# A change to a kernel

A Trainium2 kernel in raw Bass. Each change is traced through the code before it is run; then its result is given, and at the end why.

## The inputs

The reference program's inputs, by name, type and shape:

~~~text
x: float32 [8, 256, 256]
ctx_1024: float32 [8, 256, 256]
fside_Bx1xSxS2_0: float32 [8, 1, 256, 256]
L0_attn_in_proj_w: float32 [256, 1288]
L0_attn_conv_weight: float32 [768, 1, 4]
L0_attn_conv_bias: float32 [768]
L0_attn_dt_bias: float32 [8]
L0_attn_A_log: float32 [8]
L0_attn_D_param: float32 [8]
L0_attn_norm_weight: float32 [512]
L0_attn_out_proj_w: float32 [512, 256]
L0_xattn_Wq: float32 [1024, 256]
L0_xattn_Wk: float32 [1024, 256]
L0_xattn_Wv: float32 [1024, 256]
L0_xattn_Wo: float32 [256, 1024]
L0_ffn_g1: float32 [256]
L0_ffn_g2: float32 [256]
L0_ffn_wq: float32 [256, 256]
L0_ffn_wk: float32 [256, 64]
L0_ffn_wv: float32 [256, 64]
L0_ffn_wo: float32 [256, 256]
L0_ffn_gate: float32 [256, 4]
L0_ffn_w1: float32 [4, 256, 768]
L0_ffn_w2: float32 [4, 768, 256]
L0_ffn_w3: float32 [4, 256, 768]
~~~

## The kernel

This version passes the check below. Parts that the changes do not touch are left out, as marked.

~~~python
from contextlib import ExitStack
import numpy as np
import concourse.bass as bass
from concourse import mybir
F32 = mybir.dt.float32
I32 = mybir.dt.int32
FR = mybir.dt.float32r
ALU = mybir.AluOpType
ACT = mybir.ActivationFunctionType
AX_X = mybir.AxisListType.X
P = 128
B, S, D = 8, 256, 256
# ... lines 13 to 17 left out
QT = S // P
# ... lines 19 to 23 left out
XH, XD = 16, 64
XI = XH * XD
ET = XI // P
AH, AKV, AD = 16, 4, 16
# ... lines 28 to 41 left out
SW = SLOTS + SLOTS % 2
# ... lines 43 to 61 left out
def semaphores(nc, ctx, stage, names):
    return {n: ctx.enter_context(nc.semaphore(f"{stage}_{n}")) for n in names.split()}
# ... lines 64 to 133 left out
def part_low(dve, out, psum, high, scale=None):
    return dve.scalar_tensor_tensor(out=out, in0=psum, scalar=1.0 if scale is None else scale,
                                    in1=high.bitcast(F32), op0=ALU.mult, op1=ALU.subtract)
# ... lines 137 to 143 left out
def load_weights(nc, ctx, I, W, RAWS, K, XN, ps, stored):
# ... lines 145 to 150 left out
    with ExitStack() as own:
# ... lines 152 to 155 left out
        high, low = W["win"]
# ... lines 157 to 172 left out
        def _(act):
# ... lines 174 to 177 left out
            act.activation(high[:, :, CONV], raw[:, :, CONV], ACT.Copy).then_inc(s["win_high"], 1)
            act.wait_ge(s["win_gate_in"], 16)
            act.activation(high[:, :, GATE], raw[:, :, GATE], ACT.Copy).then_inc(s["win_high"], 1)
            act.wait_ge(s["const_in"], 16)
            act.activation(K["identr"][:], K["const"][:, C_ID:C_ID + P], ACT.Copy).then_inc(s["identity_rounded"], 1)
            act.wait_ge(s["small_in"], 144)
            act.activation(K["alog"][:], K["alog"][:], ACT.Exp).then_inc(s["alog_exp"], 1)
            for k in range(KD):
                act.wait_ge(s["x_turned"], k + 1)
                part_high(act, K["uh"][:, k, :], ps[k][:]).then_inc(s["x_high"], 1)
        @block.vector
        def _(dve):
# ... lines 190 to 192 left out
            for i, cols in enumerate((CONV, GATE)):
                dve.wait_ge(s["win_high"], i + 1)
                dve.tensor_tensor(low[:, :, cols], raw[:, :, cols], high[:, :, cols].bitcast(F32),
                                  ALU.subtract).then_inc(s["win_low"], 1)
            for k in range(KD):
                dve.wait_ge(s["x_high"], k + 1)
                part_low(dve, K["ul"][:, k, :], ps[k][:], K["uh"][:, k, :]).then_inc(s["x_low"], 1)
# ... lines 200 to 206 left out
def project_values(pe, bank, n, context, W):
    t, half = n // 2, n % 2
    for k in range(KD):
        ins = split_matmul(pe, bank[:], [x[:, k, t * P:(t + 1) * P] for x in context],
                           [w[:, k, half * 512:(half + 1) * 512] for w in W["wv"]], k == 0, k == KD - 1)
    return ins
def gate_logits(pe, bank, K, W, ready):
    (hh, hl), gate = K["h"], W["gate"]
    for t in range(GT):
        for k in range(KD):
            ins = split_matmul(pe, bank[:, t * NE:(t + 1) * NE], [x[:, k, t * P:(t + 1) * P] for x in (hh, hl)],
# ... lines 218 to 220 left out
def project_dt(pe, bank, K, W):
    for k in range(KD):
        ins = split_matmul(pe, bank[0:NH, :], [w[:, k, PROJ - NH:PROJ] for w in W["win"]],
                           (K["uh"][:, k, :], K["ul"][:, k, :]), k == 0, k == KD - 1)
    return ins
def project_conv(pe, bank, n, K, W):
    w0 = DI + ORDER[n] * P
    for k in range(KD):
        ins = split_matmul(pe, bank[:], [w[:, k, w0:w0 + P] for w in W["win"]],
                           (K["uh"][:, k, :], K["ul"][:, k, :]), k == 0, k == KD - 1)
    return ins
def project_gate(pe, bank, t, K, W):
    for k in range(KD):
        ins = split_matmul(pe, bank[:], (K["uh"][:, k, t * P:(t + 1) * P], K["ul"][:, k, t * P:(t + 1) * P]),
                           [w[:, k, 0:DI] for w in W["win"]], k == 0, k == KD - 1)
    return ins
def stage_mamba(nc, ctx, g, I, W, RAWS, K, XN, XG, CX, ps, s, w, last):
    with ExitStack() as own:
        def sb(name, shape, dt=F32):
            return own.enter_context(nc.sbuf_tensor(f"a_{name}{g}", shape, dt))
# ... lines 241 to 259 left out
        J, T, DB, YO, SM = ps[0:2], ps[2:4], ps[4:6], ps[6], ps[7]
# ... lines 261 to 263 left out
        upto, after = K["const"][:, C_UPTO:C_UPTO + P], K["const"][:, C_AFTER:C_AFTER + P]
        AHEAD = 2 if g else 0
# ... lines 266 to 310 left out
        def _(pe):
# ... lines 312 to 322 left out
            for n in range(AHEAD, CT):
# ... lines 324 to 326 left out
                if g:
                    if n == AHEAD:
                        gate_logits(pe, T[1], K, W, s["logits_ready"])
                elif n == 0:
                    turn_dt()
                elif n <= GT:
                    project_gate(pe, ZB[n - 1], n - 1, K, W).then_inc(s["z_projected"], 1)
            def front(t):
# ... lines 335 to 361 left out
                for i, bank in enumerate(DB):
                    if t:
                        pe.wait_ge(s["decays_exp"], 2 * t - 1 + i)
                    elif i == 0:
                        pe.wait_ge(s["z_gated"], GT)
                    ins = pe.matmul(bank[:], after, av[:, t % 2, i * HH:(i + 1) * HH, :], start=True, stop=True)
# ... lines 368 to 395 left out
            def project(t):
# ... lines 397 to 399 left out
                for k in range(XT):
                    ins = split_matmul(pe, OUT[t][:, 0:D], (yh[:, t, k, :], yl[:, t, k, :]),
# ... lines 402 to 419 left out
            for n in range(4):
                ins = project_values(pe, ps[n], n, [x[:].rearrange("p (k n) -> p k n", k=KD) for x in K["context"]], W)
# ... lines 422 to 424 left out
        def _(act):
            if g == 0:
                act.wait_ge(s["dt_projected"], 1)
            act.activation(dtf, SM[0:NH, :], ACT.Copy).then_inc(s["dt_copied"], 1)
            def masks(t):
# ... lines 430 to 432 left out
                for h in range(NH):
                    ins = act.activation(av[:, t % 2, h, :], upto, ACT.Copy, scale=a[:, t, h:h + 1])
                ins.then_inc(s["decays_masked"], 1)
            for n in range(CT + 1):
                if n < CT:
                    f = ORDER[n]
                    if n >= AHEAD:
                        act.wait_ge(s["conv_projected"], n + 1 - AHEAD)
# ... lines 441 to 444 left out
                if g and n == CT:
                    act.wait_ge(s["logits_ready"], 1)
                    act.activation(K["logits"][:, (g - 1) * GT:g * GT, :], T[1][:, 0:GT * NE].rearrange("p (t e) -> p t e", e=NE),
                                   ACT.Copy).then_inc(s["logits_copied"], 1)
# ... lines 449 to 454 left out
                if 2 <= n < GT + 2:
                    t = n - 2
                    if t >= AHEAD:
                        act.wait_ge(s["z_projected"], t + 1 - AHEAD)
                    act.activation(zg[:, t, :], ZB[t][:], ACT.Silu).then_inc(s["z_gated"], 1)
            def high(t):
                act.wait_ge(s["y_turned"], t + 1)
                part_high(act, yh[:, t].rearrange("p k n -> p (k n)"), T[t % 2][:]).then_inc(s["y_high"], 1)
# ... lines 463 to 467 left out
            def split_high(i):
                n, k = SPLIT[i]
                act.wait_ge(*((w["wout_scaled"], 1) if n == "wout" else (w[f"{n}_in"], 16)))
                act.activation(piece_of(W[n][0], n, k, SIZE[n]), piece_of(RAWS[n], n, k, SIZE[n]),
                               ACT.Copy).then_inc(w["mamba_high"], 1)
            for t in range(GT):
                if t >= 2:
                    act.wait_ge(s["y_product"], t - 1)
                for j, bank in enumerate(DB):
                    act.wait_ge(s["decay_sums_half"], 2 * t + j + 1)
                    act.activation(lm[:, t % 2, j * HH:(j + 1) * HH, :], bank[:], ACT.Exp).then_inc(s["decays_exp"], 1)
# ... lines 479 to 484 left out
                if t >= 2:
                    squares(t - 2)
                    high(t - 2)
            squares(GT - 2)
            high(GT - 2)
            act.wait_ge(s["next_ctx"], 16)
            act.wait_ge(s["y_product"], GT)
            act.activation(context_high[:], CX[0][:].rearrange("p k n -> p (k n)"), ACT.Copy).then_inc(s["context_high"], 1)
            squares(GT - 1)
            high(GT - 1)
        @block.vector
        def _(dve):
            ch = Chain(dve, s["chain"])
            def convolve(n):
# ... lines 499 to 502 left out
                for k in range(1, TAPS):
                    if k > 1:
                        ch.sync()
                    ins = dve.scalar_tensor_tensor(out=out[:, :, k:], in0=src[:, :, 0:S - k],
# ... lines 507 to 529 left out
            def heads(ap):
                return ap.rearrange("p (h d) -> p h d", h=NH)
            def wide(ap):
                return ap.unsqueeze(2).to_broadcast([P, NH, HD])
            def front(t):
# ... lines 535 to 544 left out
                dve.tensor_tensor(heads(xd[:, t % 2, :]), heads(T[t % 2][:]), wide(dt[:, t, :]), ALU.mult).then_inc(s["x_times_dt"], 1)
            def decays(t):
# ... lines 547 to 549 left out
                if t % QT:
# ... lines 551 to 554 left out
                    dve.tensor_tensor(heads(xdd[:]), heads(xd[:, (t - 1) % 2, :]), wide(dec[:, t - 1, :]),
                                      ALU.mult).then_inc(s["x_decayed"], 1)
            def mid(t):
# ... lines 558 to 562 left out
                if t % QT:
                    dve.wait_ge(s["state_product"], t // QT + 1)
                    dve.wait_ge(s["chunk_decays_exp"], t + 1)
                    dve.tensor_tensor(heads(yo), heads(YO[:]), wide(dec[:, t, :]), ALU.mult).then_inc(s["state_part"], 1)
# ... lines 567 to 571 left out
            def low(t):
                dve.wait_ge(s["y_high"], t + 1)
                part_low(dve, yl[:, t].rearrange("p k n -> p (k n)"), T[t % 2][:],
                         yh[:, t].rearrange("p k n -> p (k n)")).then_inc(s["y_low"], 1)
            for i in range(GT + 1):
                if i < GT:
                    if i == 0:
                        if g == 0:
                            dve.wait_ge(w["wout_in"], 16)
                            dve.tensor_tensor(RAWS["wout"][:], RAWS["wout"][:],
                                              K["nw"][:].unsqueeze(2).to_broadcast([P, XT, D]),
# ... lines 583 to 592 left out
                if i >= 2:
                    low(i - 2)
            dve.wait_ge(s["y_squares"], GT)
            inverse_root(dve, ch, rs[:], ss[:], DI * SSM_EPS, (nt[:, 0], nt[:, 1], nt[:, 2]))
            low(GT - 1)
            for t in range(GT):
                dve.wait_ge(s["out_projected"], t + 1)
                dve.scalar_tensor_tensor(out=XG[:, t, :], in0=OUT[t][:, 0:D], scalar=rs[:, t:t + 1],
# ... lines 601 to 609 left out
def stage_cross(nc, ctx, g, W, RAWS, K, XN, XG, CX, KL, ps, s, w, last):
    with ExitStack() as own:
        def sb(name, shape, dt=F32):
            return own.enter_context(nc.sbuf_tensor(f"b_{name}{g}", shape, dt))
# ... lines 614 to 619 left out
        c = [e[:].rearrange("p (k n) -> p k n", k=KD) for e in (eh, el)]
        qst, kst = sb("qst", [P, 2, 2, GN], FR), sb("kst", [P, 2, 2, GN], FR)
        ql, kh, kl = sb("ql", [P, GN], FR), sb("kh", [P, GN], FR), sb("kl", [P, GN], FR)
        klst = KL
        va = sb("va", [P, GT, XH, XD])
        AHEAD, PB = 3, 4
        pp = sb("pp", [P, PB, QT, S])
# ... lines 627 to 638 stand in the diff
        def heads(part, j):
            if j < ET // 2:
                return first_heads[:, part, j, :]
            if j < ET // 2 + KD:
# ... lines 643 to 649 stand in the diff
            if n % 4 == 1 and n // 4 + 2 < ET:
                return n // 4 + 2, 0
            if n % 4 == 3 and n // 4 + 3 < ET:
                return n // 4 + 3, 1
            return None
        def tokens(b, qt):
            return slice((b * QT + qt) * P, (b * QT + qt + 1) * P)
# ... lines 657 to 661 left out
        def _(sp):
            clear(sp, last)
            for j in range(ET):
# ... lines 665 to 667 left out
                for hp in range(2):
                    for rows in own_rows:
                        sp.dma_start(kst[rows, j % 2, hp, :].bitcast(F32),
                                     kh[own_rows[hp], :].bitcast(F32)).then_inc(MK[j % 2], 16)
                sp.wait_ge(s["k_low"], j + 1)
                for hp in range(2):
                    for rows in own_rows:
                        sp.dma_start(klst[j % 2][rows, hp, :].bitcast(F32),
                                     kl[own_rows[hp], :].bitcast(F32)).then_inc(ML[j % 2], 16)
                sp.wait_ge(s["q_low"], j + 1)
                for hp in range(2):
                    sp.dma_start(qst[own_rows[1 - hp], j % 2, hp, :].bitcast(F32),
                                 ql[own_rows[hp], :].bitcast(F32)).then_inc(MQ[j % 2], 16)
        @block.gpsimd
        def _(pool):
            def normalise(n):
                pool.wait_ge(s["sums_inverted"], n + 1)
                pool.tensor_tensor(pp[:, n % PB], pp[:, n % PB], rc[:, n % PB].unsqueeze(2).to_broadcast([P, QT, S]),
                                   ALU.mult).then_inc(s["probs_normalised"], 1)
            for n in range(NHD):
                normalise(n)
                if n % 4 == 3 and n // 4 < len(SPLIT):
                    i = n // 4
                    name, k = SPLIT[i]
                    pool.wait_ge(w["cross_high"], i + 1)
                    pool.tensor_tensor(piece_of(W[name][1], name, k, SIZE[name]), piece_of(RAWS[name], name, k, SIZE[name]),
                                       piece_of(W[name][0], name, k, SIZE[name]).bitcast(F32),
                                       ALU.subtract).then_inc(w["cross_low"], 1)
# ... lines 696 to 710 stand in the diff
                                       [a[:, k, :] for a in x], k == 0, k == KD - 1)
                ins.then_inc(s["qk_projected"], 1)
            def scores(n):
                u, hp = n // 2, n % 2
                j, b = u // 2, u % 2
                if b == 0 and hp == 0:
                    pe.wait_ge(MQ[j % 2], 32 * (j // 2 + 1))
                    pe.wait_ge(MK[j % 2], 64 * (j // 2 + 1))
                    pe.wait_ge(ML[j % 2], 64 * (j // 2 + 1))
                if n >= 3:
                    pe.wait_ge(s["scores_masked"], 2 * (n - 2))
                for qt in range(QT):
                    out = S3[n % 3][:, qt * S:(qt + 1) * S]
                    pe.matmul(out, qst[:, j % 2, hp, tokens(b, qt)], klst[j % 2][:, hp, b * S:(b + 1) * S],
                              start=True, stop=False)
                    ins = pe.matmul(out, qst[:, j % 2, hp, tokens(b, qt)], kst[:, j % 2, hp, b * S:(b + 1) * S],
                                    start=False, stop=True)
                ins.then_inc(s["scores_ready"], 1)
            def turn(n):
# ... lines 730 to 732 left out
                else:
                    pe.wait_ge((s["q_low"], s["k_low"])[n], 2)
                for kt in range(QT):
                    for qt in range(QT):
                        ins = pe.transpose(T2[n % 2][:, kt * S + qt * P:kt * S + (qt + 1) * P],
                                           pp[:, n % PB, qt, kt * P:(kt + 1) * P], ident)
                ins.then_inc(s["probs_turned"], 1)
            def values(u):
                j, b = u // 2, u % 2
                for hp in range(2):
                    pe.wait_ge(PT[hp], u + 1)
                if u >= 2:
# ... lines 745 to 762 stand in the diff
                if k == ET - 1:
                    ins.then_inc(s["out_projected"], 1)
            for t in range(GT):
                for k in range(KD):
                    ins = pe.transpose(T2[k][:, t * P:(t + 1) * P], XN[:, t, k * P:(k + 1) * P], ident)
            ins.then_inc(s["x_turned"], 1)
            project(0, 1)
# ... lines 770 to 777 left out
            pe.wait_ge(s["v_placed_by_scalar"], NV - 2)
            pe.wait_ge(s["v_placed_by_vector"], 2)
            project(2, 1)
            for n in range(AHEAD):
                scores(n)
            for n in range(NHD + 1):
                if n + AHEAD < NHD:
                    scores(n + AHEAD)
                if n == NHD:
# ... lines 787 to 790 left out
                if n < NHD:
                    turn(n)
                if next_projection(n):
                    project(*next_projection(n))
                if 24 <= n < 31:
                    project_out(0, n - 24)
                if NHD - 2 <= n < NHD:
                    project_out(1, 2 * (n - NHD + 2))
                    project_out(1, 2 * (n - NHD + 2) + 1)
            project_out(1, 6)
            project_out(0, 7)
            project_out(1, 7)
# ... lines 803 to 809 stand in the diff
                               ACT.Copy).then_inc(s["v_placed_by_scalar"], 1)
            def place(j, which):
                act.wait_ge(s["qk_projected"], projected(j, which))
                if which == 0:
                    if j >= 2:
                        act.wait_ge(s["scores_ready"], 4 * (j - 1))
                    for hp, r in enumerate(own_rows):
                        ins = act.activation(qst[r, j % 2, hp, :], bank_of(j, which)[r, :], ACT.Copy)
                    ins.then_inc(s["q_high"], 1)
                else:
                    if j:
                        act.wait_ge(MK[(j - 1) % 2], 64 * ((j - 1) // 2 + 1))
                        act.wait_ge(s["k_low"], j)
                    act.activation(kh[:], bank_of(j, which)[:], ACT.Copy).then_inc(s["k_high"], 1)
            def high(u):
                j, b = u // 2, u % 2
# ... lines 826 to 832 stand in the diff
                    act.wait_ge(s["values_ready"], n // 2)
                act.activation(pt[:, 0, :], T2[0][:], ACT.Copy).then_inc(s["probs_placed_by_scalar"], 1)
            place_v(0)
            act.wait_ge(s["x_turned"], 1)
            for k in range(KD):
                part_high(act, uh[:, k, :], T2[k][:]).then_inc(s["x_high"], 1)
            place(0, 1)
# ... lines 840 to 843 left out
            place_v(4)
            place_v(6)
            place(1, 0)
            place(1, 1)
            for n in range(NHD + AHEAD + 2):
                if n < NHD:
                    for qt in range(QT):
                        act.wait_ge(s["scores_masked"], 2 * n + qt + 1)
                        act.activation(pp[:, n % PB, qt, :], pp[:, n % PB, qt, :], ACT.Exp, bias=nm[:, n % PB, qt:qt + 1],
                                       scale=-1.0, accum_out=sums[:, n % PB, qt:qt + 1]).then_inc(s["probs_exp"], 1)
                if n == 1:
                    place(2, 1)
                if n >= AHEAD and n - AHEAD < NHD and (n - AHEAD) % 2 == 0:
                    place_probs(n - AHEAD)
                if n >= AHEAD and next_projection(n - AHEAD):
                    place(*next_projection(n - AHEAD))
                if n % 4 == 3 and n // 4 < len(SPLIT):
                    i = n // 4
                    name, k = SPLIT[i]
                    act.wait_ge(w[f"{name}_in"], 16)
                    act.activation(piece_of(W[name][0], name, k, SIZE[name]), piece_of(RAWS[name], name, k, SIZE[name]),
                                   ACT.Copy).then_inc(w["cross_high"], 1)
                if n >= 6 and n % 2 == 0:
                    high((n - 6) // 2)
        @block.vector
# ... lines 869 to 875 stand in the diff
            def masked(n):
                b = n // 2 % 2
                dve.wait_ge(s["scores_ready"], n + 1)
                if n >= PB:
                    dve.wait_ge(s["probs_turned"], n - PB + 1)
                for qt in range(QT):
                    dve.tensor_tensor_reduce(out=pp[:, n % PB, qt, :], in0=S3[n % 3][:, qt * S:(qt + 1) * S],
                                             in1=mask[:, b * QT + qt, :], scale=-1.0, scalar=3e38, op0=ALU.add,
                                             op1=ALU.min, accum_out=nm[:, n % PB, qt:qt + 1]).then_inc(s["scores_masked"], 1)
            def invert(n):
                dve.wait_ge(s["probs_exp"], 2 * (n + 1))
                dve.reciprocal(rc[:, n % PB], sums[:, n % PB]).then_inc(s["sums_inverted"], 1)
            def place(n):
                dve.wait_ge(s["probs_turned"], n + 1)
                if n >= 2:
                    dve.wait_ge(s["values_ready"], n // 2)
                dve.tensor_copy(pt[:, 1, :], T2[1][:]).then_inc(s["probs_placed_by_vector"], 1)
# ... lines 893 to 899 stand in the diff
                    dve.wait_ge(s["q_high"], j + 1)
                    if j:
                        dve.wait_ge(MQ[(j - 1) % 2], 32 * ((j - 1) // 2 + 1))
                    for hp, r in enumerate(own_rows):
                        ins = part_low(dve, ql[r, :], bank_of(j, which)[r, :], qst[r, j % 2, hp, :])
                    ins.then_inc(s["q_low"], 1)
                else:
                    dve.wait_ge(s["k_high"], j + 1)
                    if j:
                        dve.wait_ge(ML[(j - 1) % 2], 64 * ((j - 1) // 2 + 1))
                    part_low(dve, kl[:], bank_of(j, which)[:], kh[:]).then_inc(s["k_low"], 1)
            for k in range(KD):
                dve.wait_ge(s["x_high"], k + 1)
                part_low(dve, ul[:, k, :], T2[k][:], uh[:, k, :]).then_inc(s["x_low"], 1)
            place_low(0, 1)
            place_low(0, 0)
            place_v(5)
            place_v(7)
            place_low(1, 0)
            place_low(1, 1)
            for n in range(NHD + AHEAD + 2):
                if n < NHD:
                    masked(n)
                if 1 <= n <= NHD:
# ... lines 924 to 933 stand in the diff
                dve.wait_ge(s["out_projected"], t // QT + 1)
                dve.tensor_tensor(XG[:, t, :], XG[:, t, :], RB[t], ALU.add).then_inc(s["residual_added"], 1)
                dve.wait_ge(s["residual_added"], t + 1)
                moments(dve, ch, XG[:, t, :], st[:, t, :], mv[:, t, :])
            for t in range(GT):
                add(t)
            ch.sync()
def stage_attention(nc, ctx, g, I, W, K, XN, XG, RAW, rows_of, ps, s, weights_in, last):
    weights, at_rows, at_out = rows_of
    with ExitStack() as own:
        def sb(name, shape, dt=F32):
            return own.enter_context(nc.sbuf_tensor(f"c_{name}{g}", shape, dt))
# ... lines 946 to 948 left out
        xr = sb("xr", [P, GT, D])
# ... lines 950 to 956 left out
        ln = sb("ln", [P, GT, D])
        sq, ss, rs = sb("sq", [P, D]), sb("ss", [P, GT]), sb("rs", [P, GT])
# ... lines 959 to 978 left out
        BB, SB, TB, OB = ps[0], ps[1:4], ps[4:6], ps[6:8]
        RB = (*SB, OB[0])
        NHD = 2 * AH
        PER = 2 * REP
        NEXT = (NHD - 10, NHD - 6)
        block = own.enter_context(nc.Block())
        FIRST = 2
        KB, QB, VB = TB, (OB[0], BB), (OB[1], OB[1])
# ... lines 987 to 992 left out
        def rows(r):
            return K["const"][:, C_ROW + r:C_ROW + r + 1]
        def half(t, hf):
            return t[:, :, hf * 2 * P:(hf + 1) * 2 * P]
        def turned(bank):
            return bank[:].rearrange("p (k n) -> p k n", k=KD)
# ... lines 999 to 1016 left out
        def _(pool):
# ... lines 1018 to 1026 left out
            for hf in range(2):
                pool.wait_ge(s["first_q_placed"], hf + 1)
                for r in range(FIRST, REP):
                    pool.tensor_scalar(qv[:, 0, r, cols(hf)], first_q(hf), rows(r), None,
                                       ALU.mult).then_inc(s["q_masked"], 1)
            for m in range(1, AKV):
# ... lines 1033 to 1035 left out
                for r in range(REP):
                    pool.tensor_scalar(qv[:, m % 2, r, :], qb, rows(r), None,
                                       ALU.mult).then_inc(s["q_masked"], 1)
        @block.tensor
        def _(pe):
            keep_busy(pe, OB[1], K, 16)
            transposes_in(pe, xr, ident, TB, KD, s["y_normed"], s["y_turned"])
            keep_busy(pe, OB[1], K, 10)
            pe.wait_ge(s["y_low"], KD)
            for t in range(GT):
                for k in range(KD):
                    ins = split_matmul(pe, ps[t][:, 0:AQKV], (uh[:, k, t * P:(t + 1) * P], ul[:, k, t * P:(t + 1) * P]),
# ... lines 1048 to 1059 left out
            def repeat_first(hf):
# ... lines 1061 to 1063 left out
                for part in range(2):
                    ins = pe.matmul(VB[hf][:, part * QT * P:(part + 1) * QT * P],
# ... lines 1066 to 1081 left out
            def scores(n):
# ... lines 1083 to 1097 left out
                else:
                    pe.wait_ge(s["scores_masked"], 2 * (n - 2))
                for qt in range(QT):
                    at, w = (b * QT + qt) * P, (qt + 1) * P
                    for part in range(2):
                        ins = pe.matmul(SB[n % 3][:, qt * P:qt * P + w], qv[:, m % 2, r, at:at + P],
                                        kv[:, m % 2, part, b * S:b * S + w], start=part == 0, stop=part == 1)
# ... lines 1105 to 1112 left out
            def values(n):
                u, hp = n // 2, n % 2
                b = where(n)[1]
                pe.wait_ge((s["probs_placed_by_scalar"], s["probs_placed_by_vector"])[n % 2], n // 2 + 1)
                if hp == 0 and u >= 2:
                    pe.wait_ge(s["heads_normalised"], u - 1)
                for qt, i, kt in ((0, 0, 0), (1, 1, 0), (1, 2, 1)):
                    at = (hp * QT + qt) * AKV * AVW
                    ins = pe.matmul(OB[u % 2][:, at:at + AKV * AVW], pt[:, n % 4, i * P:(i + 1) * P],
                                    v[:, b * QT + kt].rearrange("p a b -> p (a b)"), start=kt == 0, stop=kt == qt)
                ins.then_inc(s["values_ready"], 1)
            def turn_half(hf, src, bank, done):
                for k in range(KD):
                    for t in range(QT):
                        ins = pe.transpose(bank[:, (k * QT + t) * P:(k * QT + t + 1) * P],
# ... lines 1128 to 1131 left out
            keep_busy(pe, OB[1], K, 8)
# ... lines 1133 to 1140 left out
            for n in range(NHD + 1):
                if n + 2 < NHD:
                    scores(n + 2)
                if n < NHD:
# ... lines 1145 to 1159 left out
                if n == NHD - 2:
                    pe.wait_ge(s["heads_normalised"], (NHD - REP) // 2)
                    turn_half(0, ot, BB, s["heads_turned"])
            def project(t):
                pe.wait_ge(s["heads_low"], t // QT + 1)
                for k in range(KD):
                    ins = split_matmul(pe, RB[t][:, 0:D], (oh[:, k, t * P:(t + 1) * P], ol[:, k, t * P:(t + 1) * P]),
                                       [w[:, k, :] for w in W["awo"]], k == 0, k == KD - 1)
                ins.then_inc(s["out_projected"], 1)
            pe.wait_ge(s["scores_masked"], 2 * NHD)
            project(0)
            project(1)
            pe.wait_ge(s["heads_normalised"], NHD // 2)
            turn_half(1, ot, TB[0], s["heads_turned"])
            if g < NG - 1:
                pe.wait_ge(s["next_low"], KD)
                project_dt(pe, OB[1], K, W)
# ... lines 1177 to 1182 left out
            if g < NG - 1:
                project_conv(pe, RB[0], 1, K, W)
                project_gate(pe, RB[1], 0, K, W)
            else:
                keep_busy(pe, OB[1], K, 12)
            pe.wait_ge(s["h_normed"], GT)
            turn_half(1, xr, TB[0], s["h_turned"])
            if g < NG - 1:
                project_gate(pe, OB[0], 1, K, W).then_inc(s["next_projected"], 1)
                pe.wait_ge(s["next_projected"], 1)
        @block.scalar
        def _(act):
# ... lines 1195 to 1197 left out
            def split(t):
# ... lines 1199 to 1201 left out
                act.activation(ks[:, t, :, 0, :], k, ACT.Copy).then_inc(s["qk_high"], 1)
                act.activation(qs[:, t, :, 0, :], q, ACT.Copy).then_inc(s["qk_high"], 1)
            def copy_k(hf):
                act.wait_ge(s["k_turned"], hf + 1)
                act.activation(kT[:, cols(hf)], KB[hf][:, 0:QT * P], ACT.Copy).then_inc(s["k_copied"], 1)
            def mask_first(hf, r):
                act.wait_ge(s["first_q_built"], hf + 1)
                act.activation(qv[:, 0, r, cols(hf)], QB[hf][:, 0:QT * P], ACT.Copy, scale=rows(r)).then_inc(s["first_masked"], 1)
            def place_first_q(hf):
                act.wait_ge(s["first_q_built"], hf + 1)
                act.activation(first_q(hf), QB[hf][:, 0:QT * P], ACT.Copy).then_inc(s["first_q_placed"], 1)
            def place_first_kv(hf):
                act.wait_ge(s["first_kv_built"], hf + 1)
                act.activation(kv[:, 0, :, cols(hf)], VB[hf][:].rearrange("p (c n) -> p c n", c=2),
                               ACT.Copy).then_inc(s["first_kv_placed"], 1)
            def built(i):
                m, what = i // 3 + 1, i % 3
                act.wait_ge(s["built_ready"], i + 1)
                if what == 0:
                    act.wait_ge(s["q_masked"], 2 * (REP - FIRST) + REP * (m - 1))
                    ins = act.activation(qb, BB[:], ACT.Copy)
                else:
                    if m >= 2:
                        act.wait_ge(s["scores_ready"], PER * (m - 1))
                    ins = act.activation(kv[:, m % 2, what - 1, :], BB[:], ACT.Copy)
# ... lines 1227 to 1241 left out
            for n in range(NHD + 1):
                if n < NHD:
                    act.wait_ge(s["scores_masked"], 2 * n + 1)
                    act.activation(pp[:, n % 4, 0:P], pp[:, n % 4, 0:P], ACT.Exp, bias=nm[:, n % 4, 0:1],
                                   scale=-1.0).then_inc(s["probs_exp"], 1)
                    act.wait_ge(s["scores_masked"], 2 * n + 2)
                    act.activation(pp[:, n % 4, P:NB * P], pp[:, n % 4, P:NB * P], ACT.Exp, bias=nm[:, n % 4, 1:2],
                                   scale=-1.0).then_inc(s["probs_exp"], 1)
                if n >= 1 and n % 2:
# ... lines 1251 to 1254 left out
                    act.activation(pt[:, place % 4, :], TB[place % 2][:, 0:NB * P], ACT.Copy).then_inc(s["probs_placed_by_scalar"], 1)
# ... lines 1256 to 1261 left out
                if n == NHD - 1:
                    act.wait_ge(s["heads_turned"], 1)
                    part_high(act, half(oh, 0), turned(BB)).then_inc(s["heads_high"], 1)
# ... lines 1265 to 1271 left out
            part_high(act, half(oh, 1), turned(TB[0])).then_inc(s["heads_high"], 1)
# ... lines 1273 to 1275 left out
            for hf in range(2):
                act.wait_ge(s["h_turned"], hf + 1)
                for k in range(KD):
                    part_high(act, half(oh, hf)[:, k, :], turned(TB[1 - hf])[:, k, :], K["g2"][:, k:k + 1]).then_inc(s["h_high"], 1)
        @block.vector
        def _(dve):
# ... lines 1282 to 1293 left out
            for k in range(KD):
                dve.wait_ge(s["y_high"], k + 1)
                part_low(dve, ul[:, k, :], TB[k][:], uh[:, k, :], K["g1"][:, k:k + 1]).then_inc(s["y_low"], 1)
# ... lines 1297 to 1300 left out
            for t in range(GT):
                dve.wait_ge(s["qkv_projected"], t + 1)
                src, a, b = halves(ps[t][:, 0:NR * AD]), halves(ra[:, t % 2]), halves(rb[:, t % 2])
# ... lines 1304 to 1312 left out
                dve.tensor_copy(v[:, t, :, 0:AD],
                                ps[t][:, NR * AD:AQKV].rearrange("p (h d) -> p h d", d=AD)).then_inc(s["v_copied"], 1)
            def masked(n):
# ... lines 1316 to 1318 left out
                for qt in range(QT):
                    w = slice(qt * P, qt * P + (qt + 1) * P)
                    dve.tensor_tensor_reduce(out=pp[:, n % 4, w], in0=SB[n % 3][:, w], in1=causal[:, (QT - 1 - qt) * P:QT * P],
                                             scale=-AD ** -0.5, scalar=3e38, op0=ALU.add, op1=ALU.min,
                                             accum_out=nm[:, n % 4, qt:qt + 1]).then_inc(s["scores_masked"], 1)
# ... lines 1324 to 1328 left out
            def normalise(u):
# ... lines 1330 to 1332 left out
                src = OB[u % 2][:, 0:2 * QT * AKV * AVW].rearrange("p (h q d) -> p h q d", h=2, q=QT)
# ... lines 1334 to 1338 left out
            def next_norm(step):
# ... lines 1340 to 1343 left out
                elif step == GT:
# ... lines 1345 to 1347 left out
                elif step == GT + 1:
                    root_first(dve, ch, rstn[:], tmp)
                elif step == GT + 2:
# ... lines 1351 to 1355 left out
            for n in range(NHD + 3):
                if n < NHD:
# ... lines 1358 to 1360 left out
                if n - 3 in NEXT:
                    k = NEXT.index(n - 3)
                    dve.wait_ge(s["next_high"], k + 1)
                    part_low(dve, ul[:, k, :], BB[:], uh[:, k, :]).then_inc(s["next_low"], 1)
                if 1 <= n <= NHD and (n - 1) % 2:
# ... lines 1366 to 1368 left out
                if n == NHD:
                    dve.wait_ge(s["heads_high"], 1)
                    part_low(dve, half(ol, 0), turned(BB), half(oh, 0)).then_inc(s["heads_low"], 1)
            def add(t):
                dve.wait_ge(s["out_projected"], t + 1)
                dve.wait_ge(s["layer_norm_ready"], t + 1)
                dve.tensor_tensor(ln[:, t, :], ln[:, t, :], RB[t][:, 0:D], ALU.add).then_inc(s["h_ready"], 1)
# ... lines 1376 to 1378 left out
            def norm(hf):
                dve.wait_ge(s["h_squares"], QT * (hf + 1))
                two = slice(hf * QT, (hf + 1) * QT)
                inverse_root(dve, ch, rs[:, two], ss[:, two], D * RMS_EPS, (nt[:, 0, two], nt[:, 1, two], nt[:, 2, two]))
                for t in range(hf * QT, (hf + 1) * QT):
                    dve.tensor_scalar(xr[:, t, :], ln[:, t, :], rs[:, t:t + 1], float(D) ** 0.5,
                                      ALU.mult, ALU.mult).then_inc(s["h_normed"], 1)
            def low(hf):
                dve.wait_ge(s["h_high"], (hf + 1) * KD)
                for k in range(KD):
                    part_low(dve, half(ol, hf)[:, k, :], turned(TB[1 - hf])[:, k, :], half(oh, hf)[:, k, :],
                             K["g2"][:, k:k + 1]).then_inc(s["h_low"], 1)
            add(0)
            add(1)
            dve.wait_ge(s["heads_high"], 2)
            part_low(dve, half(ol, 1), turned(TB[0]), half(oh, 1)).then_inc(s["heads_low"], 1)
# ... lines 1395 to 1405 left out
def stage_experts(nc, ctx, I, K, W, RAW, normed_rows, out, at_stage, ps, s, stored):
    with ExitStack() as own:
        def sb(name, shape, dt=F32):
            return own.enter_context(nc.sbuf_tensor("e_" + name, shape, dt))
# ... lines 1410 to 1426 left out
        ids, which = sb("ids", [P, SW], I32), sb("which", [P, SW], I32)
# ... lines 1428 to 1438 left out
        upto, after = K["const"][:, C_UPTO:C_UPTO + P], K["const"][:, C_AFTER:C_AFTER + P]
# ... lines 1440 to 1490 left out
        def _(pe):
# ... lines 1492 to 1524 left out
            def turn_hidden(n):
# ... lines 1526 to 1529 left out
                for m in range(HT):
                    bank, c = (HT0, m * P) if m < 4 else (HT1, (m - 4) * P)
# ... lines 1532 to 1567 left out
        def _(act):
            act.wait_ge(s["logits_ready"], 1)
            act.activation(lg[:, NT - GT:NT, :], LG[:, 0:GT * NE].rearrange("p (t e) -> p t e", e=NE),
                           ACT.Copy).then_inc(s["logits_copied"], 1)
# ... lines 1572 to 1575 left out
            for i in range(len(PIECES)):
                act.activation(piece(wh, i), piece(RAW, i), ACT.Copy).then_inc(s["weights_high"], 1)
                if i == 5:
                    act.wait_ge(s["chosen"], 2)
                    act.activation(ch_[:], comb[:], ACT.Copy).then_inc(s["weights_rounded"], 1)
# ... lines 1581 to 1585 left out
            for n in range(SLOTS + 1):
# ... lines 1587 to 1589 left out
                if n:
# ... lines 1591 to 1593 left out
                    act.activation(hh[:, (n - 1) % 2, 0:4].rearrange("p a b -> p (a b)"), HT0[:], ACT.Copy).then_inc(s["hidden_high"], 1)
                    act.wait_ge(s["hidden_turned"], 2 * n)
                    act.activation(hh[:, (n - 1) % 2, 4:HT].rearrange("p a b -> p (a b)"), HT1[:, 0:END],
                                   ACT.Copy).then_inc(s["hidden_high"], 1)
# ... lines 1598 to 1603 left out
        def _(dve):
# ... lines 1605 to 1696 left out
            def gated(n, bank, cols, silu_, done):
                dve.wait_ge(silu_, n + 1)
                dve.tensor_tensor(p3[:, n % 2, cols], th[:, n % 2, cols], bank, ALU.mult).then_inc(done, 1)
# ... lines 1700 to 1704 left out
            def scale_rows(n):
# ... lines 1706 to 1708 left out
                dve.tensor_scalar(ys[:, n % 2, :], DN[n % 2][:, 0:D], ws[:, n:n + 1], None, ALU.mult).then_inc(s["rows_scaled"], 1)
# ... lines 1710 to 1751 left out
def decoder_layer(nc, I, out):
    with ExitStack() as ctx:
        def sb(name, shape, dt=F32):
            return ctx.enter_context(nc.sbuf_tensor(name, shape, dt))
        ps = [ctx.enter_context(nc.psum_tensor(f"bank{i}", [P, 512], F32)) for i in range(8)]
# ... lines 1757 to 1764 left out
        with ExitStack() as attn:
            sA = semaphores(nc, attn, "a", SEM_A)
            sB = semaphores(nc, attn, "b", SEM_B)
            def sb(name, shape, dt=F32):
                return attn.enter_context(nc.sbuf_tensor(name, shape, dt))
            at_weights = nc.sbuf_base
            W = {"gate": gate}
            RAWS = {"gate": nc.alloc_sbuf_tensor_at("raw_gate", [P, KD, NE], F32, offset=at_gate_low)}
            for n, shape in (("win", [P, KD, PROJ]), ("wout", [P, XT, D]), ("wq", [P, KD, XI]), ("wk", [P, KD, XI]),
# ... lines 1774 to 1776 left out
                high = sb(n + "_high", shape, FR)
# ... lines 1778 to 1805 left out
def kernel(x, ctx_1024, fside_Bx1xSxS2_0, L0_attn_in_proj_w, L0_attn_conv_weight, L0_attn_conv_bias, L0_attn_dt_bias,
# ... lines 1807 to 1812 left out
    def rows(w):
# ... lines 1814 to 1837 left out
    I = {n: nc.dram_tensor(f"in_{n}", a.shape, F32, kind="ExternalInput").ap()
                           for n, a in ((n, arrays[f"in_{n}"]) for n in laid)}
# ... lines 1840 to 1843 left out
~~~

## The check

Each version is built for the chip and then run in the instruction-level simulator with its race detector on. The run must end, and the outputs must be finite and agree with the reference within bounds. A version can fail by a data race, a semaphore race, a deadlock, NaN or inf, wrong values, a read of memory that it has not written, or a refusal by the build. The simulator fills memory that was never written with NaN and refuses most reads of bytes that still belong to an earlier tile.

## Change 1, to the kernel above

~~~diff
--- before.py
+++ after.py
@@ -627,12 +627,14 @@
         nm, sums, rc = sb("nm", [P, PB, QT]), sb("sums", [P, PB, QT]), sb("rc", [P, PB, QT])
         pt = sb("pt", [P, 2, 2 * S])
         first_heads = sb("first_heads", [P, 2, ET // 2, GN], FR)
-        PJ, S3, T2, O2 = ps[0], ps[1:4], ps[4:6], ps[6:8]
+        PJ, S3, T2 = (ps[0], ps[7]), ps[1:4], ps[4:6]
+        O2 = ps[6][:, 0:S], ps[6][:, S:2 * S]
+        VB = (PJ[0], *S3)
         ident = K["const"][:, C_ID:C_ID + P]
         NU = ET * 2
         NHD = 2 * NU
         NV = GT * 2
-        RB = [bank[:, i * D:(i + 1) * D] for bank in (PJ, S3[2]) for i in range(QT)]
+        RB = [bank[:, i * D:(i + 1) * D] for bank in PJ for i in range(QT)]
         SIZE = {n: W[n][0].shape[1] * W[n][0].shape[2] for n in LATE}
         SPLIT = pieces([n for n in LATE if n not in IN_MAMBA], SIZE) if g == 0 else []
         block = own.enter_context(nc.Block())
@@ -643,7 +645,7 @@
                 return (eh, el)[part][:, (j - ET // 2) * GN:(j - ET // 2 + 1) * GN]
             return K[("uh", "ul")[part]][:, j - ET // 2 - KD, :]
         def bank_of(j, which):
-            return (*O2, *T2)[2 * j + which] if j < 2 else PJ
+            return (ps[6], PJ[1], *T2)[2 * j + which] if j < 2 else PJ[which]
         def projected(j, which):
             return 2 * j + which + 1 if j == 1 else 2 * j + (1 - which) + 1
         def next_projection(n):
@@ -696,15 +698,14 @@
         @block.tensor
         def _(pe):
             def project_v(n):
-                bank = (PJ, *S3)[n % 4]
+                bank = VB[n % 4]
                 pe.wait_ge(s["v_placed_by_scalar"], n - 3)
                 project_values(pe, bank, n, c, W).then_inc(s["v_projected"], 1)
             def project(j, which):
-                if j >= 2:
-                    if which == 0:
-                        pe.wait_ge(s["k_low"], j + 1)
-                    elif j >= 3:
-                        pe.wait_ge(s["q_low"], j)
+                if j == 2:
+                    pe.wait_ge(*((s["v_placed_by_scalar"], NV - 2) if which == 0 else (s["k_low"], 1)))
+                elif j > 2:
+                    pe.wait_ge(s[("q_low", "k_low")[which]], j)
                 w, x = (W["wq"], (uh, ul)) if which == 0 else (W["wk"], c)
                 for k in range(KD):
                     ins = split_matmul(pe, bank_of(j, which)[:], [a[:, k, j * P:(j + 1) * P] for a in w],
@@ -745,18 +746,15 @@
                     pe.wait_ge(s["heads_low"], u - 1)
                 for kt in range(QT):
                     for hp, rows in enumerate(own_rows):
-                        ins = pe.matmul(O2[u % 2][rows, 0:S], va[:, b * QT + kt, 2 * j + hp, :],
+                        ins = pe.matmul(O2[u % 2][rows, :], va[:, b * QT + kt, 2 * j + hp, :],
                                         pt[:, hp, kt * S:(kt + 1) * S], start=kt == 0, stop=kt == QT - 1)
                 ins.then_inc(s["values_ready"], 1)
             def project_out(b, k):
                 pe.wait_ge(s["heads_low"], 2 * k + b + 1)
                 if k == 0:
-                    if b:
-                        pe.wait_ge(s["scores_masked"], 2 * (NHD - 2))
-                    else:
-                        pe.wait_ge(s["q_low"], ET)
-                        if g == 0:
-                            pe.wait_ge(w["cross_low"], 2)
+                    pe.wait_ge(s[("q_low", "k_low")[b]], ET)
+                    if g == 0 and b == 0:
+                        pe.wait_ge(w["cross_low"], 2)
                 for i, t in enumerate(range(b * QT, (b + 1) * QT)):
                     ins = split_matmul(pe, RB[t], [heads(part, k)[:, t * P:(t + 1) * P] for part in range(2)],
                                        [w[:, k, :] for w in W["wo"]], k == i == 0, k == ET - 1 and i == QT - 1)
@@ -803,7 +801,7 @@
         @block.scalar
         def _(act):
             def place_v(n):
-                t, half, bank = n // 2, n % 2, (PJ, *S3)[n % 4]
+                t, half, bank = n // 2, n % 2, VB[n % 4]
                 if n >= 4:
                     act.wait_ge(s["v_projected"], n - 3)
                 act.activation(va[:, t, half * 8:half * 8 + 8, :], bank[:].rearrange("p (h d) -> p h d", h=8),
@@ -826,7 +824,7 @@
                 act.wait_ge(s["values_ready"], u + 1)
                 if j >= ET // 2:
                     act.wait_ge(s["qk_projected"], projected(ET - 1, 1 if j < ET // 2 + KD else 0))
-                act.activation(heads(0, j)[:, b * S:(b + 1) * S], O2[u % 2][:, 0:S], ACT.Copy).then_inc(s["heads_high"], 1)
+                act.activation(heads(0, j)[:, b * S:(b + 1) * S], O2[u % 2], ACT.Copy).then_inc(s["heads_high"], 1)
             def place_probs(n):
                 act.wait_ge(s["probs_turned"], n + 1)
                 if n >= 2:
@@ -869,7 +867,7 @@
         def _(dve):
             ch = Chain(dve, s["chain"])
             def place_v(n):
-                t, half, bank = n // 2, n % 2, (PJ, *S3)[n % 4]
+                t, half, bank = n // 2, n % 2, VB[n % 4]
                 dve.wait_ge(s["v_projected"], n - 3)
                 dve.tensor_copy(va[:, t, half * 8:half * 8 + 8, :],
                                 bank[:].rearrange("p (h d) -> p h d", h=8)).then_inc(s["v_placed_by_vector"], 1)
@@ -893,7 +891,7 @@
             def low(u):
                 j, b = u // 2, u % 2
                 dve.wait_ge(s["heads_high"], u + 1)
-                part_low(dve, heads(1, j)[:, b * S:(b + 1) * S], O2[u % 2][:, 0:S],
+                part_low(dve, heads(1, j)[:, b * S:(b + 1) * S], O2[u % 2],
                          heads(0, j)[:, b * S:(b + 1) * S]).then_inc(s["heads_low"], 1)
             def place_low(j, which):
                 if which == 0:
@@ -924,10 +922,10 @@
                     invert(n - 1)
                 if n == 3:
                     place_low(2, 1)
+                elif n > AHEAD and next_projection(n - AHEAD - 1):
+                    place_low(*next_projection(n - AHEAD - 1))
                 if n >= AHEAD and n - AHEAD < NHD and (n - AHEAD) % 2:
                     place(n - AHEAD)
-                if n >= AHEAD and next_projection(n - AHEAD):
-                    place_low(*next_projection(n - AHEAD))
                 if n >= 6 and n % 2 == 0:
                     low((n - 6) // 2)
             def add(t):
~~~

### Trace

**1. The hunks, in order.**
- Setup: `PJ` becomes `(ps[0], ps[7])`. `O2` becomes the two 256-column halves of `ps[6]`. `VB` names ps[0] to ps[3]. `RB` holds halves of ps[0] and ps[7].
- `bank_of`: j=0 gives ps[6]/ps[7], j=1 gives T2, later j gives `PJ[which]`.
- PE: `project_v` uses `VB`. `project` has new waits on v_placed_by_scalar, k_low and q_low.
- `values` writes `O2[u % 2][rows, :]`. `project_out` waits on q_low or k_low at ET, and the scores_masked wait is gone.
- ACT: `place_v` uses `VB`, and `high` reads `O2[u % 2]`.
- DVE: `place_v` and `low` likewise. `place_low` moves one trip later and ahead of `place`.

**2. Constants and shapes.** ET = 1024/128 = 8, NU = 16, NHD = 32, GT = 4 (two batches of QT = 2), NV = 8. A bank is 512 fp32, so each half is 256 columns, which equals both S and D. `O2[u % 2][rows, :]` is [64, 256], as before. `VB` equals the old `(PJ, *S3)`. j=0 still lands on ps[6] and ps[7]. Operands are legal: PE writes PSUM, ACT and DVE read it.

**3. Are banks 0 and 7 free for projections?** ps[0] carried v pieces 0 and 4, both placed by ACT. Vector places 5 and 7, so six pieces are ACT's and NV-2 = 6 covers both before project(2,0). ps[7] carried (0,1). project(2,1) waits k_low 1, and `place_low(0,1)` itself waits k_high 1, so both readers are finished. For j=3, project(3,0) waits q_low 3 and project(3,1) waits k_low 3: exactly the readers of (2,0) and (2,1). At j=7 the counts are 7. The split is covered.

**4. Does the later `place_low` close a cycle?** next_projection(1) = (2,0), (3) = (3,1), (5) = (3,0), (19) = (7,1), (21) = (7,0). DVE now runs these at trips 5, 7, 9, 23, 25; (2,1) stays at 3.
First: PE trip 5 wants q_low 3 for project(3,0). DVE trip 5 needs scores_ready 6, given by PE trip 2, and q_high 3, given at ACT trip 4. It proceeds.
Middle: scores(4j) is issued in PE trip 4j-3 and wants MQ for j. q_low j+1 comes in DVE trip 4j-3, after masked(4j-3), whose scores came in PE trip 4j-6. For j=4, scores(16) in trip 13 needs DVE trip 13, and masked(13) uses scores(13) from trip 10.
Last: `project_out(0, 0)` at PE trip 24 wants q_low 8, given in DVE trip 25. masked(25) needs scores(25), from PE trip 22, and probs_turned 22. ACT place(7,0) is in its trip 24 and needs qk_projected 16, given in PE trip 21. No cycle appears. The placement of `values` is in left-out lines 787-790, so its exact trip is unseen.

**5. Output projection.** ps[0] was last used by (7,0), and q_low 8 closes it. ps[7] was last used by (7,1), and k_low 8 closes it, so the removed scores_masked wait guarded only S3[2], no longer in `RB`. Accumulation: `start` is `k == i == 0`, true once per bank. By the Trainium skill's page on PSUM, that clears the bank's written bits on the touched quadrants, so the i=1 half overwrites first and then adds. b=0 and b=1 have separate banks. `add` reads ps[0] after out_projected 1 while PE may still be writing ps[7], a different bank.

**6. First use of ps[6] by values.** values(0) has no heads_low wait. Yet scores(0) waited MQ[0] ≥ 32, whose DMAs follow q_low 1, and q_low follows both reads of (0,0). PE order then covers values(0).

**7. Written bits in ps[6].** values(u) with kt=0 starts over 64 rows and clears bits over the whole bank on those two quadrants. Unit u-1 has already issued its kt=1 matmuls, and only bits are cleared, so the finished half's data stays. Numbers are intact if the accesses do not overlap in time.

**8. Who may read ps[6] while PE writes it?** PE: `pe.wait_ge(s["heads_low"], u - 1)` for u ≥ 2. ACT high(u) waits `values_ready, u + 1`. DVE low(u) waits `heads_high, u + 1`.
- u=1: no heads_low wait. values(1) can write columns 256-511 while high(0), released by values_ready 1, reads columns 0-255.
- u=6: values(6) waits heads_low 5, meaning low(4) finished. high(5) needs only values_ready 6, already given by values(5). Nothing puts high(5) or low(5) before values(6).
- u=15: values(15) waits heads_low 14, which is low(13). high(14) and low(14) are free.

Formerly u and u-1 lay in ps[6] and ps[7]; now they share every quadrant of one bank.

**9. Does another wait order them indirectly?** values(6) also waits PT[0] and PT[1] ≥ 7. The vector part is place(13), in DVE trip 16. The scalar part is place_probs(12), in ACT trip 15. high(5) is in ACT trip 16, after exp(16), and low(5) is in DVE trip 16 directly after place(13). So the producers values(6) needs stand just before the two readers on their own queues, and neither reader is awaited. The opposite direction is open too: high(5) needs values_ready 6, not 7, and the scores for masked(16) were issued in PE trip 13. exp(16) needs only masked(16), which precedes place(13). ACT's copy can thus run just as place(13) releases PE's four matmuls. Nothing printed orders the pair, and the timing puts them close together.

**10. Is disjointness of columns enough?** The same PSUM page says that different addresses in one bank and quadrant still collide between TensorE and a reader, without arbitration: the guard must be per bank × quadrant. PE writes rows 0-63 and 64-127, and the readers cover all 128 rows. The printed stages elsewhere respect this: attention's DVE `low` waits for all KD of h_high before touching a bank ACT reads.

**11. Weighing.** Shapes, bank reuse, accumulation and slot order close, and no hang shows. An uncovered item is values(u) against high(u-1) and low(u-1) in ps[6], repeated for u=1 to 15. The forecast is a PSUM bank conflict reported as a race; the main doubt is whether the detector judges banks or only bytes.

Verdict before the run: it fails with a data race (chance of passing: 17 in 100).

### Result

The version failed with a data race.

~~~text
PsumBankConflict: PSUM bank conflict (core 0): Activation READ(bank6) and the earlier PE WRITE(bank6) both use PSUM bank 6, partitions 0-31, and nothing orders them: the earlier instruction is PE instruction #382 and engine Activation is only synchronized with PE instructions through #375.
Prior Instruction I-1379 :  PE Matmult out=[dt.float32@bank6_set+256:[[512, 64], [1, 256]]] in=[dt.float32@b_pt0_set+256:[[1024, 128], [1, 256]], dt.float32@b_va0_set+3072:[[4096, 128], [1, 64]]] start_tensor_calc=False stop_tensor_calc=True tile_size=(128, 64) tile_position=(0, 0) 
Current Instruction I-2036 : ACT Activation wait:S[b_values_ready]>=1 out=[dt.float32r@b_first_heads0_set:[[4096, 128], [1, 256]]] in=[dt.float32@bank6_set:[[512, 128], [1, 256]], 0, 1, 0] func=ActivationFunctionType.Copy  update:S[b_heads_high]++1
~~~

## Trying a fix

Step 8, case u=1: I-1379 is `values(1)`'s kt=1 matmul at bank6+256, I-2036 is `high(0)`, which through `values_ready` 1 knows PE only to #375, not #382. `values(u)` must wait for `low(u-1)`, the last reader, for every u above 0.

~~~diff
--- before.py
+++ after.py
@@ -743,6 +743,6 @@
                 for hp in range(2):
                     pe.wait_ge(PT[hp], u + 1)
-                if u >= 2:
-                    pe.wait_ge(s["heads_low"], u - 1)
+                if u:
+                    pe.wait_ge(s["heads_low"], u)
                 for kt in range(QT):
                     for hp, rows in enumerate(own_rows):
~~~

`heads_low` u means `low(u-1)` is done, hence `high(u-1)` too, so bank 6 passes from PE to ACT to DVE and back. The new risk is a cycle: `low(u-1)` and `high(u-1)` stand in trip 2u+4, whose scores, turns and projections PE issues by trip 2u+1, while `values(u)` needs `turn(2u+1)` and so likely stands in PE trip 2u+2. No cycle follows; a fault hidden behind the first remains the smaller doubt. Chance of passing: 88 in 100.

The patched version passed the check.

The run confirms that values(u) behind low(u-1) closes the reported pair and any like it, and that the added wait makes no cycle; the patched version was not run on a chip. The forecast's place for `values` rests on left-out lines. One point in the cause is loose: ACT's #375 more likely comes from `qk_projected` 7, for which place(3,1) waits earlier in ACT trip 6, than from `values_ready` 1. If `values(1)` stands in PE trip 4, the four matmuls of `scores(7)` and the first two of `values(1)` are #376 to #381. The patch cures the fault and gives up overlap between values(u) and the previous unit's readers.

## Why change 1 failed

The deciding rule, stated by the message and by the Trainium skill's PSUM page, orders accesses by bank and quadrant even when columns are disjoint. In the original kernel the same waits were enough, because O2 alternated between ps[6] and ps[7].

A run on the chip could go wrong: that page records collisions between TensorE writes and ScalarE reads at disjoint columns, with error status and mostly wrong read data, when the accesses overlap in time.

The trace in hindsight. The forecast was right. Step 8 decided it: it named the reported pair. Step 10 supplied the rule, and the result settles step 11's doubt about whether the detector judges banks or bytes. Step 9's reading that the PT waits leave the readers unordered agrees with the message for u=1; the message does not reach its u=6 timing. Step 4 noted that the call to `values` is left out, and the patched version's pass bears out its finding of no cycle, now with a stricter wait. Step 3's six ACT placements rest partly on left-out lines. The later pairs, including low(u-1), are likely but not named by the message; the patched version orders them too.

To carry over. When a two-bank rotation is folded into two column halves of one PSUM bank, check that each TensorE write is ordered after the readers of the immediately preceding unit on the same quadrants, since a wait written for alternate banks leaves that unit's ScalarE and VectorE reads unordered.
